# A change to a kernel

A Trainium2 kernel in raw Bass. Each change is traced through the code before it is run; then its result is given, and at the end why.

## The inputs

From the reference program:

~~~python
kernel_name = 'mk_decoder_postln_d1_seqx_r4_80d229'
~~~

The reference program's inputs, by name, type and shape:

~~~text
x: float32 [8, 512, 256]
ctx_1024: float32 [8, 1601, 256]
L0_attn_pos_phases: float32 [4096, 256]
L0_attn_Wpv: float32 [256, 256]
L0_attn_bpv: float32 [256]
L0_attn_Wk: float32 [256, 256]
L0_attn_bk: float32 [256]
L0_attn_Wkv: float32 [256, 256]
L0_attn_bkv: float32 [256]
L0_attn_Wg1: float32 [512, 256]
L0_attn_bg1: float32 [256]
L0_attn_Wg2: float32 [256, 1]
L0_attn_bg2: float32 [1]
L0_attn_Wb1: float32 [256, 128]
L0_attn_bb1: float32 [128]
L0_attn_Wb2: float32 [128, 2]
L0_attn_bb2: float32 [2]
L0_attn_ln_g: float32 [256]
L0_attn_ln_b: float32 [256]
L0_attn_Wo: float32 [256, 256]
L0_attn_bo: float32 [256]
L0_xattn_Wq: float32 [256, 256]
L0_xattn_bq: float32 [256]
L0_xattn_Wk: float32 [256, 256]
L0_xattn_bk: float32 [256]
L0_xattn_Wv: float32 [256, 256]
L0_xattn_bv: float32 [256]
L0_xattn_Wo: float32 [256, 256]
L0_xattn_bo: float32 [256]
L0_ffn_Wr: float32 [256, 8]
L0_ffn_br: float32 [8]
L0_ffn_W1: float32 [8, 256, 1024]
L0_ffn_b1: float32 [8, 1024]
L0_ffn_W2: float32 [8, 1024, 256]
L0_ffn_b2: float32 [8, 256]
~~~

## The kernel

This version passes the check below. Parts that the changes do not touch are left out, as marked.

~~~python
import math
from contextlib import ExitStack
import concourse.bass as bass
from concourse import mybir
P = 128
F32 = mybir.dt.float32
BF16 = mybir.dt.bfloat16
U32 = mybir.dt.uint32
I32 = mybir.dt.int32
ALU = mybir.AluOpType
ACT = mybir.ActivationFunctionType
AX_X = mybir.AxisListType.X
class Steps:
    def __init__(self, before):
        self.before, self.n = before, 0
    def next(self):
        self.n += 1
        return self.before + self.n
def last_user(k, buffer_of):
    same = [p for p, buf in enumerate(buffer_of) if buf == buffer_of[k]]
    before = [p for p in same if p < k]
    return (0, before[-1]) if before else (-1, same[-1])
def decoder_layer(nc, a, out):
    B, L, D = a["x"].shape
    S = a["ctxT"].shape[-1]
    S_REAL = a["S_REAL"]
    H = 16
    DH = D // H
    C = D // P
    TT = L // P
    E = a["W1"].shape[0]
    HID = a["W1"].shape[-1]
    HC = HID // P
    GH = 4
    G = H // GH
    NG = B * G
# ... lines 37 to 54 left out
    v_all = nc.dram_tensor("v_all", [B, G, P, ST * GH * DH], F32, kind="Internal").ap()
    attn_all = nc.dram_tensor("attn_all", [NG, P, L], F32, kind="Internal").ap()
    ROW = D + 2
    AT_DEST, AT_WEIGHT = D, D + 1
    TOKENS = B * L
    REGION = TOKENS + P
    NO_DEST = 4 * TOKENS
    NO_TILE = E * REGION
    TILES = 2 * TOKENS // P + E
    xs = nc.dram_tensor("xs", [E * REGION + P, ROW], F32, kind="Internal").ap()
    y_all = nc.dram_tensor("y_all", [2 * TOKENS, D], F32, kind="Internal").ap()
    x2_all = nc.dram_tensor("x2_all", [B, L, D], F32, kind="Internal").ap()
    x1_all = nc.dram_tensor("x1_all", [B, L, D], F32, kind="Internal").ap()
    with ExitStack() as top:
        def sem(name):
            return top.enter_context(nc.semaphore(name))
# ... lines 71 to 74 left out
        psum = top.enter_context(nc.psum_tensor("psum", [P, 8, 512], F32))
        sb = tensors(top)
        ident = sb("ident", [P, P])
# ... lines 78 to 87 left out
        before = sb("before", [P, P])
        ones = sb("ones", [P, P])
        dest_ids = sb("dest_ids", [P, 2, B * TT])
        region_at = sb("region_at", [P, E])
# ... lines 92 to 98 left out
        consts_loaded = sem("consts_loaded")
        N_CONSTS = 0
        consts_made = sem("consts_made")
        ident_zeroed = sem("ident_zeroed")
        derived_ready = sem("derived_ready")
        def wait_alone(eng, *waits):
            waits = [(s, n) for s, n in waits if not isinstance(n, int) or n > 0]
            for _, n in waits:
                if not isinstance(n, int):
                    eng.to_reg(n)
# ... lines 109 to 114 stand in the diff
            wg1 = sb("wg1", [P, 2 * C, D])
            wb1 = sb("wb1", [P, C, P])
            wg2_wide = sb("wg2_wide", [P, C, P])
            wb2_wide = sb("wb2_wide", [P, P])
            mcols = sb("mcols", [P, 4])
            pos = sb("pos", [P, C, L])
            turns = sb("turns", [P, C, L])
            pos_cos = sb("pos_cos", [P, C, L])
            pos_sin = sb("pos_sin", [P, C, L])
# ... lines 124 to 165 left out
            (xt_loaded0, xt_loaded1, pos_ready, trig_ready, pv_ready, kz_ready, gh_ready, bh_ready,
             gate_z_ready, kv_ready, bw_z_ready, mean_ready, var_ready, mix_out_ready, x1t_ready,
             q_ready) = (sem(n) for n in (
# ... lines 169 to 172 left out
            (phase_ready, gate_h_ready, blend_h_ready, gate_t_ready, key_trig_ready, act_abs, bexp_ready,
             bsum_r_ready, gate_rs_ready, act_ln, squares_ready, rstd_b_ready, ln_ready, rstd_ready,
             x1t_copied, q_copied) = (sem(n) for n in (
# ... lines 176 to 178 left out
            (dve_pos, dve_mix, pv_used, below_max_ready, gate_sum_ready, bsum_ready, kv_used,
             blended_ready, centred_ready, normed_ready, moments_ready, x1_ready) = (
                 sem(n) for n in ("dve_pos", "dve_mix", "pv_used", "below_max_ready",
                                  "gate_sum_ready", "bsum_ready", "kv_used", "blended_ready",
                                  "centred_ready", "normed_ready", "moments_ready", "x1_ready"))
            x_bo_ready = sem("x_bo_ready")
            dve_front, dve_end, gate_ln_ready, bsum_ln_ready, mid_ln, end_ln = (sem(n) for n in (
                "dve_front", "dve_end", "gate_ln_ready", "bsum_ln_ready", "mid_ln", "end_ln"))
            x2bo_ready, pool_split, q_split, q_stored, x1_stored, y_ready = (
                sem(n) for n in ("x2bo_ready", "pool_split", "q_split", "q_stored", "x1_stored", "y_ready"))
            consts = [
# ... lines 190 to 196 left out
                (dest_ids[:], a["dest_ids"]),
                (region_at[:], a["region_at"]),
# ... lines 199 to 203 left out
            ] + [(t[:], a[n].rearrange("(c p) d -> p c d", p=P)) for t, n in (
                (wpv, "Wpv"), (wk, "Wk"), (wkv, "Wkv"), (wo, "Wo"), (wq, "xWq"))]
            N_CONSTS = 16 * len(consts)
            DVE_FRONT, DVE_END = 29, 4
            def pipeline(eng, step):
                for c in range(2):
                    step(c, c // 2, c % 2, True, c >= 1, False)
                with eng.Fori(1, B // 2) as it:
                    for h in range(2):
# ... lines 213 to 221 stand in the diff
                    for tile, src in consts:
                        sp.dma_start(tile, src).then_inc(consts_loaded, 16)
                    def load(b, h):
                        for c in range(C):
                            sp.dma_start(xt[:, h, c, 1:L + 1], a["xT"][b, c]).then_inc(xt_loaded[h], 16)
                        sp.dma_start(xin[:, h], a["x"][b].rearrange("(t p) d -> p t d", p=P)).then_inc(xt_loaded[h], 16)
                    for h in range(2):
                        load(h, h)
                    with sp.Fori(1, B // 2) as it:
                        for h in range(2):
# ... lines 232 to 234 left out
                            load(b, h)
                @block.gpsimd
                def _(pool):
                    pool.memset(ident[:], 0.0).then_inc(ident_zeroed, 1)
# ... lines 239 to 245 left out
                    for e in range(E):
                        pool.memset(iota8[:, e:e + 1], float(e))
                    pool.wait_ge(ident_zeroed, 1)
                    pool.affine_select(out=ident[:], in_=ident[:], compare_op=ALU.not_equal, fill=1.0, base=0,
                                       pattern=[[-1, P]], channel_multiplier=1).then_inc(consts_made, 1)
                    pool.wait_ge(consts_loaded, N_CONSTS)
                    def step(c, it, h, front, mid, end):
                        if mid:
                            m, hm = c - 1, 1 - h
                            wait_alone(pool, (y_ready, m), (xt_loaded[hm], 48 * (it + h)))
                            pool.tensor_tensor(x2bo[:], xin[:, hm], rows[:, BO:BO + 1, :].to_broadcast([P, TT, D]),
                                               ALU.add).then_inc(x_bo_ready, 1)
                            pool.wait_ge(x_bo_ready, m + 1)
                            pool.tensor_tensor(x2bo[:], x2bo[:], xin[:, hm], ALU.add).then_inc(x2bo_ready, 1)
                        if end:
                            e = c - 2
                            wait_alone(pool, (x1_ready, e + 1))
                            pool.dma_start(x1_all[e].rearrange("(t p) d -> p t d", p=P), x1[:]).then_inc(x1_stored, 16)
                            wait_alone(pool, (q_stored, 16 * PARTS * e), (q_copied, e + 1))
                            pool.tensor_scalar(q_out[:, 0], q_f[:], 1.0, None, ALU.mult).then_inc(pool_split, 1)
                            pool.wait_ge(pool_split, 3 * e + 1)
                            pool.tensor_tensor(q_rest[:], q_f[:], q_out[:, 0], ALU.subtract).then_inc(pool_split, 1)
                            wait_alone(pool, (pool_split, 3 * e + 2))
                            pool.tensor_scalar(q_out[:, 1], q_rest[:], 1.0, None, ALU.mult).then_inc(pool_split, 1)
                            pool.wait_ge(pool_split, 3 * e + 3)
                            pool.tensor_tensor(q_out[:, 2], q_rest[:], q_out[:, 1], ALU.subtract).then_inc(q_split, 1)
                            wait_alone(pool, (q_split, e + 1))
                            for part in range(PARTS):
                                pool.dma_start(q_parts[part, e].rearrange("(c p) l -> p c l", p=P),
                                               q_out[:, part]).then_inc(q_stored, 16)
                    pipeline(pool, step)
# ... lines 277 to 279 left out
                def _(pe):
# ... lines 281 to 286 left out
                    def step(c, it, h, front, mid, end):
                        b, m, e = c, c - 1, c - 2
                        now = lambda k: xt[:, h, k % C, 1 - k // C:L + 1 - k // C]
                        if front:
                            pe.wait_ge(xt_loaded[h], 48 * (it + 1))
                            wait(pe, phase_ready, b)
                            project(0, wk, now, C).then_inc(kz_ready, 1)
                            wait(pe, kv_used, b)
                            project(2, wg1, now, 2 * C).then_inc(gh_ready, 1)
                            wait(pe, below_max_ready, b)
# ... lines 297 to 299 left out
                        if end:
                            if front:
                                pe.wait_ge(pv_used, b)
                            wait(pe, q_copied, e)
# ... lines 304 to 310 left out
                        if front:
# ... lines 312 to 317 left out
                            wait(pe, pv_used, b)
                            wait(pe, y_ready, e + 1)
# ... lines 320 to 323 left out
                        if mid:
                            wait(pe, rstd_b_ready, m)
# ... lines 326 to 352 left out
                def _(act):
                    def step(c, it, h, front, mid, end):
                        b, m, e = c, c - 1, c - 2
                        if front:
# ... lines 357 to 361 left out
                            wait(act, gate_z_ready, b)
# ... lines 363 to 365 left out
                            wait(act, bw_z_ready, b)
                            act.wait_ge(bh_ready, b + 1)
                            act.activation(blend_h[:], psum[:, 4], ACT.Gelu, bias=col(BB1)).then_inc(blend_h_ready, 1)
                            wait(act, gate_sum_ready, b)
# ... lines 370 to 374 left out
                            wait(act, blended_ready, b)
# ... lines 376 to 385 left out
                        if end:
                            act.wait_ge(end_ln, e + 1)
                            act.activation(rstd[:], rstd_ln[:], ACT.Exp, scale=-0.5).then_inc(rstd_ready, 1)
                        if front:
                            act.wait_ge(gate_ln_ready, b + 1)
                            act.activation(gate_rs[:], gate_ln[:], ACT.Exp, scale=-0.5).then_inc(gate_rs_ready, 1)
                            act.wait_ge(below_max_ready, b + 1)
                            act.activation(bexp[:, 0], below_max[:, 0], ACT.Exp)
                            act.activation(bexp[:, 1], below_max[:, 1], ACT.Exp, scale=-1.0).then_inc(bexp_ready, 1)
                        if mid:
                            wait(act, var_ready, m)
                            act.wait_ge(centred_ready, m + 1)
                            act.activation(squares[:], centred[:], ACT.Square).then_inc(squares_ready, 1)
                        if end:
                            wait(act, q_ready, e)
                            act.wait_ge(x1t_ready, e + 1)
                            act.activation(x1t[:], psum[:, 5:7], ACT.Copy).then_inc(x1t_copied, 1)
# ... lines 403 to 408 left out
                        if mid:
                            act.wait_ge(mid_ln, m + 1)
                            act.activation(rstd_b[:], var_ln[:], ACT.Exp, scale=-0.5).then_inc(rstd_b_ready, 1)
                        if front:
                            act.wait_ge(bsum_ln_ready, b + 1)
                            act.activation(bsum_r[:], bsum_ln[:], ACT.Exp, scale=-1.0).then_inc(bsum_r_ready, 1)
                        if mid:
                            wait(act, mix_out_ready, m)
# ... lines 417 to 421 left out
                        if end:
                            wait(act, q_split, e)
# ... lines 424 to 434 left out
                def _(v):
                    v.wait_ge(consts_loaded, N_CONSTS)
                    v.tensor_tensor(mcols[:, 1:2], col(WB2), col(WB2 + 1), ALU.subtract).then_inc(dve_pos, 1)
# ... lines 438 to 443 left out
                    v.tensor_scalar(turns[:], pos[:], 1.0 / TWO_PI, ROUND, ALU.mult, ALU.add).then_inc(dve_pos, 1)
# ... lines 445 to 447 left out
                    v.scalar_tensor_tensor(pos[:], turns[:], -TWO_PI_HI, pos[:], ALU.mult, ALU.add).then_inc(dve_pos, 1)
# ... lines 449 to 454 left out
                    v.scalar_tensor_tensor(turns[:], pos[:], -1.0, pos[:], ALU.mult, ALU.max).then_inc(pos_ready, 1)
                    v.wait_ge(trig_ready, 1)
                    def step(c, it, h, front, mid, end):
                        b, m, e = c, c - 1, c - 2
                        steps = Steps(DVE_FRONT * b)
# ... lines 460 to 469 left out
                        if front:
                            v.wait_ge(gate_t_ready, b + 1)
                            v.tensor_scalar(gate[:], gate_t[:], 0.5, 0.5, ALU.mult, ALU.add).then_inc(dve_front, 1)
                            s = steps.next()
                            wait(v, gate_rs_ready, b)
# ... lines 475 to 588 left out
        with ExitStack() as ctx:
# ... lines 590 to 607 left out
            with nc.Block() as block:
# ... lines 609 to 644 left out
                def _(act):
                    act.wait_ge(neg_bk_ready, 1)
                    with act.Fori(0, B // 2) as it:
                        for h in range(2):
# ... lines 649 to 653 left out
                            for j in range(KJ):
# ... lines 655 to 661 left out
                                act.activation(k_out[:, kb, 0], k_f[:, kb], ACT.Copy).then_inc(k_hi, 1)
# ... lines 663 to 666 left out
                def _(pool):
                    with pool.Fori(0, B // 2) as it:
                        for h in range(2):
                            b = 2 * it + h
                            for j in range(KJ):
                                kb = j % K_BUFS
                                pool.wait_ge(k_mid, KJ * b + j + 1)
                                pool.tensor_tensor(k_out[:, kb, 2], k_rest[:, kb], k_out[:, kb, 1],
                                                   ALU.subtract).then_inc(k_split, 1)
# ... lines 676 to 688 left out
                def _(v):
                    v.tensor_scalar(neg_bk[:], cols[:, XBK:XBK + C], -SCALE, None, ALU.mult).then_inc(neg_bk_ready, 1)
# ... lines 691 to 713 left out
        ffn_loaded = sem("ffn_loaded")
        with ExitStack() as ctx:
# ... lines 716 to 729 left out
            heads_loaded = (sem("heads_loaded0"), sem("heads_loaded1"))
            (pads_zeroed, scores_ready, max_ready, exp_done, inv_ready, v_scaled_ready, pv_done,
             attn_copied) = (sem(n) for n in (
                 "pads_zeroed", "scores_ready", "max_ready", "exp_done", "inv_ready", "v_scaled_ready", "pv_done",
                 "attn_copied"))
            attn_stored = (sem("attn_stored0"), sem("attn_stored1"))
# ... lines 736 to 752 left out
            with nc.Block() as block:
                @block.sync
                def _(sp):
                    def load(n, h):
                        for slot in range(len(Q_SLOTS)):
                            at = slice(slot * DH, (slot + 1) * DH)
                            qd = q_parts[Q_SLOTS[slot]].rearrange("b (g j d) l -> (b g) d j l", g=G, j=GH)[n]
                            kd = k_parts[K_SLOTS[slot]].rearrange("b (g j d) s -> (b g) d j s", g=G, j=GH)[n]
                            sp.dma_start(qst[at, h], qd).then_inc(heads_loaded[h], 16)
                            sp.dma_start(kst[at, h], kd).then_inc(heads_loaded[h], 16)
                        sp.dma_start(vst[:, h].rearrange("p t f -> p (t f)"),
                                     v_all.rearrange("b g p f -> (b g) p f")[n]).then_inc(heads_loaded[h], 16)
                    def store(n, h):
                        sp.wait_ge(attn_copied, n + 2)
                        sp.dma_start(attn_all[n], attn[:, h]).then_inc(attn_stored[h], 16)
# ... lines 768 to 858 left out
                def _(act):
                    act.wait_ge(pads_zeroed, 1)
                    act.sem_inc(exp_done, CREDIT)
                    with act.Fori(0, NG // 2) as it:
                        for tile in range(N_TILE):
# ... lines 864 to 866 left out
                            for sub in range(2):
# ... lines 868 to 870 left out
                                for i in range(2):
                                    j = 2 * sub + i
                                    last = act.activation(probs[0:r, pb, j, :], psum[0:r, 2 * sbuf + i, :], ACT.Exp,
# ... lines 874 to 879 left out
        with ExitStack() as ctx:
            sb = tensors(ctx)
            xwo = sb("xwo", [P, G, D])
            at_in = sb("at_in", [P, 2, G, L])
            x1_in = sb("x1_in", [P, 2, TT, D])
            y2 = sb("y2", [P, TT, D])
            stats2 = sb("stats2", [P, TT, 6])
            moments2 = sb("moments2", [P, TT, 2])
            rstd2_ln = sb("rstd2_ln", [P, TT])
            rstd2 = sb("rstd2", [P, TT])
            rows_out = sb("rows_out", [P, 2, 2, TT, ROW])
            x2t = sb("x2t", [P, C, L])
            x2b = sb("x2b", [P, TT, D])
            mask = sb("mask", [P, TT, E])
            slot_at = sb("slot_at", [P, TT + 1, E])
            slot_of = sb("slot_of", [P, TT, E])
            slot_own = sb("slot_own", [P, 2, TT, E])
            slot_f = sb("slot_f", [P, 2 * TT])
            slot_u = sb("slot_u", [P, 2, 2 * TT], U32)
            pad_row = sb("pad_row", [P, ROW])
# ... lines 900 to 916 left out
            gap = sb("gap", [P, TT])
            egap = sb("egap", [P, TT])
            den = sb("den", [P, TT])
            w01 = sb("w01", [P, 2, TT])
            wts = sb("wts", [P, TT, E])
            wts_t = sb("wts_t", [E, L])
            xwo_loaded = sem("xwo_loaded")
            route_loaded = (sem("route_loaded0"), sem("route_loaded1"))
            (x1bo_ready, proj_ready, y2_ready, dve_route, moments2_ready, act_ln2, rstd2_ready, x2_ready, x2t_ready,
             x2t_copied, twin_ready, logits_z_ready, logits_ready, gap_ready, egap_ready, wts_ready, wts_t_ready,
             wts_t_copied, b2_ready, acc_ready) = (sem(n) for n in (
# ... lines 928 to 970 stand in the diff
                            .then_inc(pads_stored, 16)
                    pool.dma_start(xs[NO_TILE:NO_TILE + P], pad_row[:]).then_inc(pads_stored, 16)
                    pool.wait_ge(pads_stored, 16 * (E + 1))
                    for h in range(2):
# ... lines 975 to 985 stand in the diff
                                    last = pe.matmul(psum[:, t // 2, (t % 2) * D:(t % 2 + 1) * D],
# ... lines 987 to 1149 stand in the diff
                        v.wait_ge(plan, plans.next())
                    planned(v.tensor_tensor(pad_f[:], slot_at[:, 0], own_row[:].to_broadcast([P, E]), ALU.add))
                    v.tensor_copy(pad_u[:], pad_f[:]).then_inc(pads_ready, 1)
                    planned(v.tensor_tensor(n_rows[:], slot_at[0:1, 0], region_at[0:1], ALU.subtract))
                    planned(v.tensor_scalar(n_rows[:], n_rows[:], (P - 1) / 2, 1.0 / P, ALU.add, ALU.mult))
                    planned(v.tensor_scalar(n_rows[:], n_rows[:], ROUND, None, ALU.add))
                    planned(v.tensor_scalar(n_tiles[:], n_rows[:], -ROUND, None, ALU.add))
                    planned(v.tensor_tensor_scan(ends[:], n_tiles[:], n_tiles[:], 0.0, ALU.add, ALU.bypass))
                    planned(v.tensor_scalar(skip[:], n_tiles[:], -float(P), float(REGION), ALU.mult, ALU.add))
# ... lines 1159 to 1161 left out
                    planned(v.tensor_tensor(past_skip[:], past[:],
                                            skip[:].rearrange("p (o e) -> p o e", o=1).to_broadcast(each), ALU.mult))
                    v.tensor_reduce(expert_f[:], past[:], AX_X, ALU.add)
                    planned(v.tensor_reduce(row_f[:], past_skip[:], AX_X, ALU.add))
                    planned(v.scalar_tensor_tensor(row_g[:], tile_no[:], float(P), row_f[:], ALU.mult, ALU.add))
                    v.tensor_scalar(tile_row[:], row_g[:], float(NO_TILE), None, ALU.min)
                    v.tensor_scalar(tile_expert[:], expert_f[:], float(E - 1), None, ALU.min)
        with ExitStack() as ctx:
# ... lines 1170 to 1179 left out
            rows_loaded = (sem("rows_loaded0"), sem("rows_loaded1"))
            y_scattered = (sem("y_scattered0"), sem("y_scattered1"))
            xs_t_ready, xst_copied, w1_ready, w2_ready, mm1_done, h_ready, mm2_done, y_scaled = (sem(n) for n in (
                "xs_t_ready", "xst_copied", "w1_ready", "w2_ready", "mm1_done", "h_ready", "mm2_done", "y_scaled"))
            with nc.Block() as block:
                @block.sync
                def _(sp):
                    def load(j, n, h):
                        row = sp.value_load(tile_row[0:1, j], min_val=0, max_val=NO_TILE)
                        sp.dma_start(rows_in[:, h], xs[bass.ds(row, P)]).then_inc(rows_loaded[h], 16)
                    load(slice(0, 1), 0, 0)
                    with sp.Fori(0, TILES // 2) as it:
                        for h in range(2):
                            n = 2 * it + h + 1
                            sp.wait_ge(xst_copied, n)
                            load(bass.ds(n, 1), n, 1 - h)
                @block.tensor
                def _(pe):
                    def turn(half, count):
                        pe.wait_ge(rows_loaded[half], count)
                        for k in range(C):
                            last = pe.transpose(psum[:, half, k * P:(k + 1) * P],
                                                rows_in[:, half, k * P:(k + 1) * P], ident[:])
# ... lines 1203 to 1249 left out
                def _(v):
                    def weights(j, half):
                        e = v.value_load(tile_expert[0:1, j], min_val=0, max_val=E - 1)
                        at = bass.ds(e, 1)
                        v.tensor_copy(b1[:, half], b1_cols[:, at, :].rearrange("p o c -> p (o c)"))
                        v.tensor_copy(w1[:, half], w1_all[:, at].rearrange("p o c h -> p (o c) h")).then_inc(w1_ready, 1)
                        v.tensor_copy(w2[:, half], w2_all[:, at].rearrange("p o c d -> p (o c) d")).then_inc(w2_ready, 1)
# ... lines 1257 to 1280 left out
        with ExitStack() as ctx:
# ... lines 1282 to 1290 left out
            y_loaded = (sem("y_loaded0"), sem("y_loaded1"))
            out_stored = (sem("out_stored0"), sem("out_stored1"))
            pair_ready, y3_ready, stats3_ready, moments3_ready, act_ln3, rstd3_ready, out_ready = (sem(n) for n in (
                "pair_ready", "y3_ready", "stats3_ready", "moments3_ready", "act_ln3", "rstd3_ready", "out_ready"))
            with nc.Block() as block:
# ... lines 1296 to 1344 left out
                def _(act):
                    with act.Fori(0, B // 2) as it:
                        for h in range(2):
# ... lines 1348 to 1351 left out
                            act.activation(rstd3[:, h], rstd3_ln[:], ACT.Exp, scale=-0.5).then_inc(rstd3_ready, 1)
# ... lines 1353 to 1360 left out
def kernel(**inputs):
# ... lines 1362 to 1366 left out
    B, L, D = x.shape
    S = ctx.shape[1]
# ... lines 1369 to 1376 left out
    E, TT = w[f + "W1"].shape[0], L // P
    tokens = np.arange(B * L, dtype=np.float32).reshape(B * TT, P).T
    arrays = {
        "before": np.triu(np.ones((P, P), np.float32), 1),
        "dest_ids": np.stack([tokens, tokens + B * L], axis=1),
        "region_at": np.tile(np.arange(E, dtype=np.float32) * (B * L + P), (P, 1)),
# ... lines 1383 to 1407 left out
~~~

## The check

Each version is built for the chip and then run in the instruction-level simulator with its race detector on. The run must end, and the outputs must be finite and agree with the reference within bounds. A version can fail by a data race, a semaphore race, a deadlock, NaN or inf, wrong values, a read of memory that it has not written, or a refusal by the build. The simulator fills memory that was never written with NaN and refuses most reads of bytes that still belong to an earlier tile.

## Change 1, to the kernel above

~~~diff
--- before.py
+++ after.py
@@ -109,6 +109,9 @@
             eng.wait_ge(consts_made, 1)
             for s, n in waits:
                 eng.wait_ge(s, n)
+        def wait(eng, s, n):
+            if not isinstance(n, int) or n > 0:
+                eng.wait_ge(s, n)
         with ExitStack() as ctx:
             sb = tensors(ctx)
             wpv, wk, wkv, wo, wq = (sb(n, [P, C, D]) for n in ("wpv", "wk", "wkv", "wo", "wq"))
@@ -213,9 +216,6 @@
                         step(2 * it + h, it, h, True, True, True)
                 for c in range(B, B + 2):
                     step(c, c // 2, c % 2, False, c == B, True)
-            def wait(eng, s, n):
-                if not isinstance(n, int) or n > 0:
-                    eng.wait_ge(s, n)
             with nc.Block() as block:
                 @block.sync
                 def _(sp):
@@ -928,43 +928,55 @@
                  "x1bo_ready", "proj_ready", "y2_ready", "dve_route", "moments2_ready", "act_ln2", "rstd2_ready",
                  "x2_ready", "x2t_ready", "x2t_copied", "twin_ready", "logits_z_ready", "logits_ready", "gap_ready",
                  "egap_ready", "wts_ready", "wts_t_ready", "wts_t_copied", "b2_ready", "acc_ready"))
-            ROUTE_STEPS = 28
+            NORM_STEPS, ROUTE_STEPS = 4, 24
+            def pipeline(eng, step):
+                for c in range(2):
+                    step(c, 0, c, True, c == 1)
+                with eng.Fori(1, B // 2) as it:
+                    for h in range(2):
+                        step(2 * it + h, it, h, True, True)
+                step(B, B // 2, 0, False, True)
             mask_ready, ranks_ready, slots_ready, numbered, pads_made, pads_ready, plan = (sem(n) for n in (
                 "mask_ready", "ranks_ready", "slots_ready", "numbered", "pads_made", "pads_ready", "plan"))
             scattered = (sem("scattered0"), sem("scattered1"))
             pads_stored = sem("pads_stored")
-            x2b_stored = sem("x2b_stored")
+            x2b_stored, dve_norm = sem("x2b_stored"), sem("dve_norm")
             with nc.Block() as block:
                 @block.sync
                 def _(sp):
+                    def load(b, h):
+                        sp.dma_start(at_in[:, h], attn_all.rearrange("(b g) p l -> b p g l", g=G)[b]) \
+                            .then_inc(route_loaded[h], 16)
+                        sp.dma_start(x1_in[:, h], x1_all[b].rearrange("(t p) d -> p t d", p=P)) \
+                            .then_inc(route_loaded[h], 16)
                     sp.dma_start(xwo[:], a["xWo"].rearrange("g p d -> p g d")).then_inc(xwo_loaded, 16)
-                    with sp.Fori(0, B // 2) as it:
-                        for h in range(2):
-                            b = 2 * it + h
-                            sp.wait_ge(y2_ready, 2 * it)
-                            sp.dma_start(at_in[:, h], attn_all.rearrange("(b g) p l -> b p g l", g=G)[b]) \
-                                .then_inc(route_loaded[h], 16)
-                            sp.dma_start(x1_in[:, h], x1_all[b].rearrange("(t p) d -> p t d", p=P)) \
-                                .then_inc(route_loaded[h], 16)
+                    for h in range(2):
+                        load(h, h)
+                    with sp.Fori(1, B // 2) as it:
+                        for h in range(2):
+                            sp.wait_ge(y2_ready, 2 * it + h - 1)
+                            load(2 * it + h, h)
                 @block.gpsimd
                 def _(pool):
-                    with pool.Fori(0, B // 2) as it:
-                        for h in range(2):
-                            b = 2 * it + h
+                    def step(c, it, h, front, back):
+                        if front:
                             pool.wait_ge(route_loaded[h], 32 * (it + 1))
                             pool.tensor_tensor(x1_in[:, h], x1_in[:, h],
                                                rows[:, XBO:XBO + 1, :].to_broadcast([P, TT, D]), ALU.add) \
                                 .then_inc(x1bo_ready, 1)
-                            pool.wait_ge(scattered[h], 16 * 2 * TT * it)
-                            pool.tensor_copy(rows_out[:, h, :, :, AT_DEST],
-                                             dest_ids[:, :, bass.ds(b * TT, TT)]).then_inc(numbered, 1)
-                            wait_alone(pool, (numbered, b + 1), (twin_ready, b + 1), (slots_ready, b + 1))
+                        if back:
+                            e, he = c - 1, 1 - h
+                            wait(pool, scattered[he], 16 * 2 * TT * (it - he))
+                            pool.tensor_copy(rows_out[:, he, :, :, AT_DEST],
+                                             dest_ids[:, :, bass.ds(e * TT, TT)]).then_inc(numbered, 1)
+                            wait_alone(pool, (numbered, e + 1), (twin_ready, e + 1), (slots_ready, e + 1))
                             for i in range(2):
                                 for t in range(TT):
                                     at = i * TT + t
                                     pool.indirect_dma_start(
-                                        xs, bass.IndirectOffsetOnAxis(slot_u[:, h, at:at + 1], 0),
-                                        rows_out[:, h, i, t, :], None).then_inc(scattered[h], 16)
+                                        xs, bass.IndirectOffsetOnAxis(slot_u[:, he, at:at + 1], 0),
+                                        rows_out[:, he, i, t, :], None).then_inc(scattered[he], 16)
+                    pipeline(pool, step)
                     pool.wait_ge(pads_ready, 1)
                     for e in range(E):
                         pool.indirect_dma_start(xs, bass.IndirectOffsetOnAxis(pad_u[:, e:e + 1], 0), pad_row[:], None) \
@@ -975,11 +987,10 @@
                         pool.wait_ge(scattered[h], 16 * TT * B)
                 @block.tensor
                 def _(pe):
-                    pe.wait_ge(xwo_loaded, 16)
-                    with pe.Fori(0, B // 2) as it:
-                        for h in range(2):
-                            b = 2 * it + h
-                            pe.wait_ge(y2_ready, b)
+                    def step(c, it, h, front, back):
+                        b, e, he = c, c - 1, 1 - h
+                        if front:
+                            wait(pe, y2_ready, b)
                             pe.wait_ge(route_loaded[h], 32 * (it + 1))
                             for t in range(TT):
                                 for g in range(G):
@@ -987,163 +998,175 @@
                                                      at_in[:, h, g, t * P:(t + 1) * P], xwo[:, g, :],
                                                      start=g == 0, stop=g == G - 1)
                             last.then_inc(proj_ready, 1)
-                            pe.wait_ge(x2t_copied, b)
-                            pe.wait_ge(x2_ready, b + 1)
+                        if back:
+                            wait(pe, x2t_copied, e)
+                            pe.wait_ge(x2_ready, e + 1)
                             for k in range(C):
                                 for t in range(TT):
                                     last = pe.transpose(psum[:, 2 + k, t * P:(t + 1) * P],
-                                                        rows_out[:, h, 0, t, k * P:(k + 1) * P], ident[:])
+                                                        rows_out[:, he, 0, t, k * P:(k + 1) * P], ident[:])
                             last.then_inc(x2t_ready, 1)
-                            pe.wait_ge(slots_ready, b)
-                            pe.wait_ge(x2t_copied, b + 1)
+                            wait(pe, slots_ready, e)
+                            pe.wait_ge(x2t_copied, e + 1)
                             for t in range(TT):
                                 for k in range(C):
                                     last = pe.matmul(psum[:, 4, t * E:(t + 1) * E], x2t[:, k, t * P:(t + 1) * P],
                                                      router_w[:, k, :], start=k == 0, stop=k == C - 1)
                             last.then_inc(logits_z_ready, 1)
-                            pe.wait_ge(mask_ready, b + 1)
+                            pe.wait_ge(mask_ready, e + 1)
                             pe.matmul(psum[:, 4, 64:64 + TT * E], before[:], mask[:].rearrange("p t e -> p (t e)"),
                                       start=True, stop=True)
                             pe.matmul(psum[:, 4, 128:128 + TT * E], ones[:], mask[:].rearrange("p t e -> p (t e)"),
                                       start=True, stop=True).then_inc(ranks_ready, 1)
-                            pe.wait_ge(wts_t_copied, b)
-                            pe.wait_ge(wts_ready, b + 1)
+                            wait(pe, wts_t_copied, e)
+                            pe.wait_ge(wts_ready, e + 1)
                             for t in range(TT):
                                 last = pe.transpose(psum[0:E, 5, t * P:(t + 1) * P], wts[:, t, :], ident[:])
                             last.then_inc(wts_t_ready, 1)
-                            pe.wait_ge(acc_ready, b)
-                            pe.wait_ge(wts_t_copied, b + 1)
+                            wait(pe, acc_ready, e)
+                            pe.wait_ge(wts_t_copied, e + 1)
                             for t in range(TT):
                                 last = pe.matmul(psum[:, 6 + t // 2, (t % 2) * D:(t % 2 + 1) * D],
                                                  wts_t[:, t * P:(t + 1) * P], b2_rows[:], start=True, stop=True)
                             last.then_inc(b2_ready, 1)
+                    pe.wait_ge(xwo_loaded, 16)
+                    pipeline(pe, step)
                 @block.scalar
                 def _(act):
-                    with act.Fori(0, B // 2) as it:
-                        for h in range(2):
-                            b = 2 * it + h
+                    def step(c, it, h, front, back):
+                        b, e, he = c, c - 1, 1 - h
+                        if back:
+                            wait(act, logits_z_ready, e)
+                            act.wait_ge(x2t_ready, e + 1)
+                            act.activation(x2t[:], psum[:, 2:4], ACT.Copy).then_inc(x2t_copied, 1)
+                        if front:
                             act.wait_ge(moments2_ready, b + 1)
                             act.activation(rstd2_ln[:], moments2[:, :, 1], ACT.Ln, bias=eps_col[:]).then_inc(act_ln2, 1)
                             act.wait_ge(act_ln2, b + 1)
                             act.activation(rstd2[:], rstd2_ln[:], ACT.Exp, scale=-0.5).then_inc(rstd2_ready, 1)
-                            act.wait_ge(logits_z_ready, b)
-                            act.wait_ge(x2t_ready, b + 1)
-                            act.activation(x2t[:], psum[:, 2:4], ACT.Copy).then_inc(x2t_copied, 1)
-                            act.wait_ge(scattered[h], 16 * 2 * TT * it)
+                        if back:
+                            act.wait_ge(gap_ready, e + 1)
+                            act.activation(egap[:], gap[:], ACT.Exp).then_inc(egap_ready, 1)
+                        if front:
+                            wait(act, scattered[h], 16 * 2 * TT * it)
                             act.wait_ge(x2_ready, b + 1)
                             act.activation(rows_out[:, h, 1, :, 0:D], rows_out[:, h, 0, :, 0:D], ACT.Copy) \
                                 .then_inc(twin_ready, 1)
-                            act.wait_ge(gap_ready, b + 1)
-                            act.activation(egap[:], gap[:], ACT.Exp).then_inc(egap_ready, 1)
-                            act.wait_ge(b2_ready, b)
-                            act.wait_ge(wts_t_ready, b + 1)
+                        if back:
+                            wait(act, b2_ready, e)
+                            act.wait_ge(wts_t_ready, e + 1)
                             act.activation(wts_t[:], psum[0:E, 5], ACT.Copy).then_inc(wts_t_copied, 1)
-                            act.wait_ge(acc_ready, b + 1)
-                            act.dma_start(x2_all[b].rearrange("(t p) d -> p t d", p=P), x2b[:]).then_inc(x2b_stored, 16)
+                            act.wait_ge(acc_ready, e + 1)
+                            act.dma_start(x2_all[e].rearrange("(t p) d -> p t d", p=P), x2b[:]).then_inc(x2b_stored, 16)
+                    pipeline(act, step)
                     act.wait_ge(x2b_stored, 16 * B)
                 @block.vector
                 def _(v):
-                    v.memset(pad_row[:], 0.0).then_inc(pads_made, 1)
-                    v.tensor_copy(slot_at[:, 0], region_at[:])
-                    v.wait_ge(pads_made, 1)
-                    v.memset(pad_row[:, AT_DEST:AT_DEST + 1], float(NO_DEST)).then_inc(pads_made, 1)
-                    with v.Fori(0, B // 2) as it:
-                        for h in range(2):
-                            b = 2 * it + h
-                            step = Steps(ROUTE_STEPS * b)
-                            def wide(t):
-                                return t.rearrange("p t d -> p (t d)").rearrange("p (n f) -> p n f", n=2)
+                    def wide(t):
+                        return t.rearrange("p t d -> p (t d)").rearrange("p (n f) -> p n f", n=2)
+                    def step(c, it, h, front, back):
+                        b, e, he = c, c - 1, 1 - h
+                        norms = Steps(NORM_STEPS * b)
+                        steps = Steps(ROUTE_STEPS * e)
+                        if front:
+                            wait(v, x2_ready, b)
                             v.wait_ge(x1bo_ready, b + 1)
                             v.wait_ge(proj_ready, b + 1)
                             v.tensor_tensor(wide(y2[:]), psum[:, 0:2], wide(x1_in[:, h]), ALU.add).then_inc(y2_ready, 1)
                             v.wait_ge(y2_ready, b + 1)
                             for t in range(TT):
-                                v.bn_stats(stats2[:, t], y2[:, t]).then_inc(dve_route, 1)
-                                s = step.next()
-                            wait_alone(v, (dve_route, s))
+                                v.bn_stats(stats2[:, t], y2[:, t]).then_inc(dve_norm, 1)
+                                s = norms.next()
+                            wait_alone(v, (dve_norm, s))
                             for t in range(TT):
                                 last = v.bn_aggr(moments2[:, t], stats2[:, t])
                             last.then_inc(moments2_ready, 1)
-                            v.wait_ge(x2t_ready, b)
-                            v.wait_ge(scattered[h], 16 * 2 * TT * it)
-                            v.wait_ge(moments2_ready, b + 1)
-                            v.wait_ge(rstd2_ready, b + 1)
-                            for t in range(TT):
-                                last = v.tensor_scalar(rows_out[:, h, 0, t, 0:D], y2[:, t], moments2[:, t, 0:1], rstd2[:, t:t + 1],
-                                                       ALU.subtract, ALU.mult)
-                            last.then_inc(x2_ready, 1)
-                            v.wait_ge(logits_z_ready, b + 1)
+                        if back:
+                            v.wait_ge(logits_z_ready, e + 1)
                             v.tensor_tensor(logits[:], psum[:, 4, 0:TT * E].rearrange("p (t e) -> p t e", t=TT),
                                             router_b[:].rearrange("p (o e) -> p o e", o=1).to_broadcast([P, TT, E]),
                                             ALU.add).then_inc(logits_ready, 1)
-                            wait_alone(v, (logits_ready, b + 1))
+                            wait_alone(v, (logits_ready, e + 1))
                             for t in range(TT):
                                 v.max(top8[:, t], logits[:, t]).then_inc(dve_route, 1)
-                                s = step.next()
+                                s = steps.next()
                             wait_alone(v, (dve_route, s))
                             for t in range(TT):
                                 v.max_index(top8_at[:, t], top8[:, t], logits[:, t]).then_inc(dve_route, 1)
-                                s = step.next()
+                                s_at = steps.next()
                             v.tensor_tensor(gap[:], top8[:, :, 1], top8[:, :, 0], ALU.subtract).then_inc(gap_ready, 1)
-                            v.wait_ge(dve_route, s)
+                        if front:
+                            wait(v, scattered[h], 16 * 2 * TT * it)
+                            v.wait_ge(moments2_ready, b + 1)
+                            v.wait_ge(rstd2_ready, b + 1)
+                            for t in range(TT):
+                                last = v.tensor_scalar(rows_out[:, h, 0, t, 0:D], y2[:, t], moments2[:, t, 0:1],
+                                                       rstd2[:, t:t + 1], ALU.subtract, ALU.mult)
+                            last.then_inc(x2_ready, 1)
+                        if back:
+                            v.wait_ge(dve_route, s_at)
                             v.tensor_copy(chosen[:], top8_at[:, :, 0:2]).then_inc(dve_route, 1)
-                            s = step.next()
-                            v.wait_ge(egap_ready, b + 1)
+                            s = steps.next()
+                            v.wait_ge(egap_ready, e + 1)
                             v.tensor_scalar(den[:], egap[:], 1.0, None, ALU.add).then_inc(dve_route, 1)
-                            s1 = step.next()
+                            s1 = steps.next()
                             v.wait_ge(dve_route, s)
                             for i in range(2):
                                 v.tensor_tensor(onehot[:, i],
                                                 iota8[:].rearrange("p (o e) -> p o e", o=1).to_broadcast([P, TT, E]),
                                                 chosen[:, :, i:i + 1].to_broadcast([P, TT, E]), ALU.is_equal) \
                                     .then_inc(dve_route, 1)
-                                s2 = step.next()
+                                s2 = steps.next()
                             v.wait_ge(dve_route, s2)
                             v.tensor_tensor(mask[:], onehot[:, 0], onehot[:, 1], ALU.add).then_inc(mask_ready, 1)
                             v.wait_ge(dve_route, s1)
                             v.reciprocal(w01[:, 0], den[:]).then_inc(dve_route, 1)
-                            s = step.next()
+                            s = steps.next()
                             v.wait_ge(dve_route, s)
                             v.tensor_tensor(w01[:, 1], w01[:, 0], egap[:], ALU.mult).then_inc(dve_route, 1)
-                            s = step.next()
+                            s = steps.next()
                             v.wait_ge(dve_route, s)
-                            v.tensor_copy(rows_out[:, h, :, :, AT_WEIGHT], w01[:])
+                            v.tensor_copy(rows_out[:, he, :, :, AT_WEIGHT], w01[:])
                             for i in range(2):
                                 v.tensor_tensor(weighted[:, i], onehot[:, i],
                                                 w01[:, i].rearrange("p (t o) -> p t o", o=1).to_broadcast([P, TT, E]),
                                                 ALU.mult).then_inc(dve_route, 1)
-                                s = step.next()
+                                s = steps.next()
                             v.wait_ge(dve_route, s)
                             v.tensor_tensor(wts[:], weighted[:, 0], weighted[:, 1], ALU.add).then_inc(wts_ready, 1)
-                            v.wait_ge(ranks_ready, b + 1)
+                            v.wait_ge(ranks_ready, e + 1)
                             for t in range(TT):
                                 v.tensor_tensor(slot_at[:, t + 1], slot_at[:, t],
                                                 psum[:, 4, 128 + t * E:128 + (t + 1) * E], ALU.add).then_inc(dve_route, 1)
-                                s = step.next()
+                                s = steps.next()
                                 v.wait_ge(dve_route, s)
                             v.tensor_tensor(slot_of[:], slot_at[:, 0:TT],
                                             psum[:, 4, 64:64 + TT * E].rearrange("p (t e) -> p t e", t=TT), ALU.add) \
                                 .then_inc(dve_route, 1)
-                            s = step.next()
+                            s = steps.next()
                             v.wait_ge(dve_route, s)
                             v.tensor_copy(slot_at[:, 0], slot_at[:, TT]).then_inc(dve_route, 1)
-                            step.next()
+                            steps.next()
                             for i in range(2):
                                 last = v.tensor_tensor(slot_own[:, i], onehot[:, i], slot_of[:], ALU.mult)
                             last.then_inc(dve_route, 1)
-                            s = step.next()
+                            s = steps.next()
                             v.wait_ge(dve_route, s)
                             v.tensor_reduce(slot_f[:], slot_own[:].rearrange("p i t e -> p (i t) e"), AX_X, ALU.add) \
                                 .then_inc(dve_route, 1)
-                            s = step.next()
+                            s = steps.next()
                             v.wait_ge(dve_route, s)
-                            v.tensor_copy(slot_u[:, h], slot_f[:]).then_inc(slots_ready, 1)
-                            v.wait_ge(b2_ready, b + 1)
-                            v.wait_ge(x2b_stored, 16 * b)
-                            v.tensor_tensor(x2b[:],
-                                            psum[:, 6:8].rearrange("p n (t d) -> p (n t) d", t=2),
-                                            rows_out[:, h, 0, :, 0:D], ALU.add).then_inc(acc_ready, 1)
-                            assert step.n == ROUTE_STEPS, step.n
+                            v.tensor_copy(slot_u[:, he], slot_f[:]).then_inc(slots_ready, 1)
+                            v.wait_ge(b2_ready, e + 1)
+                            wait(v, x2b_stored, 16 * e)
+                            v.tensor_tensor(x2b[:], psum[:, 6:8].rearrange("p n (t d) -> p (n t) d", t=2),
+                                            rows_out[:, he, 0, :, 0:D], ALU.add).then_inc(acc_ready, 1)
+                            assert steps.n == ROUTE_STEPS, steps.n
+                    v.memset(pad_row[:], 0.0).then_inc(pads_made, 1)
+                    v.tensor_copy(slot_at[:, 0], region_at[:])
+                    v.wait_ge(pads_made, 1)
+                    v.memset(pad_row[:, AT_DEST:AT_DEST + 1], float(NO_DEST)).then_inc(pads_made, 1)
+                    pipeline(v, step)
                     plans = Steps(0)
                     def planned(last):
                         last.then_inc(plan, 1)
~~~

### Trace

1. The hunks, in order.
- Hunks 1 and 2: `wait` moves from the first phase to the top scope, same body.
- Hunk 3: `NORM_STEPS, ROUTE_STEPS = 4, 24` replaces 28; a second `pipeline` with `front` (batch b = c) and `back` (batch e = c − 1); new semaphore `dve_norm`. SP loads two batches first, then waits `y2_ready >= 2*it+h-1`. Pool splits into front (`x1_in`, `x1bo_ready`) and back (`rows_out[:, he]`, `slot_u`, `scattered[he]`).
- Hunks 4 and 5: PE front is the projection into banks 0–1; back covers banks 2–7 for e.
- Hunk 5: ACT reordered as back `x2t`, front `rstd2`, back `egap`, front twin copy, back `wts_t` and store. DVE reordered as front `y2`/stats, back logits/top8/gap, front normalise, back routing; new `wait(v, x2_ready, b)`.

2. Counts. `bn_stats` runs TT times; banks 0–1 hold `t // 2` and `x2b` reads `psum[:, 6:8]` with t=2, so TT = 4 and `NORM_STEPS` = 4. Back increments of `dve_route`: 4 max, 4 max_index, chosen, den, 2 onehot, reciprocal, w01, 2 weighted, 4 slot_at, slot_of, copy, slot_own, reduce = 24. The assert holds. At c=0, `Steps(-24)` is built but never stepped. `s_at` is set in the back part and read only under `back`.

3. Pipeline indices. c=0: it 0, h 0, front only. c=1: it 0, h 1, e=0, he=0. Loop it=1: c=2 (e=1, he=1), c=3 (e=2, he=0). Tail: c=B, it=B/2, h=0, e=B−1, he=1. Each batch gets one front and one back, and he = e % 2 throughout.

4. SP loads. Batch b overwrites half h of `at_in` and `x1_in`, last used by batch b−2. The wait `y2_ready >= b−1` means the DVE add of batch b−2 has completed; that add followed `x1bo_ready` and `proj_ready` of b−2, so Pool and PE are done with the half. For b=2 the wait is 1. The two loads of one half share `route_loaded[h]` and readers wait for the full 32·(it+1); the next pair on that half is issued only after those readers finished. `xwo_loaded` is still awaited before PE's pipeline.

5. Pool's `scattered` count. Batch e needs the scatters of e−2 done: 128·(e//2). With `it - he`: c=1 gives 0; c=2 (it 1, he 1) gives 0 = 1//2; c=3 (it 1, he 0) gives 1 = 2//2; the tail gives B/2−1 = (B−1)//2. All agree. The waits are whole multiples of the 8 DMAs of a batch, and the next batch on that half is issued after this wait.

6. Deadlock, c=0. DVE: `x1bo_ready` 1, `proj_ready` 1, stats, `moments2_ready` 1; ACT gives `rstd2_ready` 1; DVE normalises, `x2_ready` 1; ACT twin copy, `twin_ready` 1.
c=1. PE: `y2_ready` 1, projection, transposes on `x2_ready` 1. ACT copies `x2t`; PE logits. DVE front reaches `moments2_ready` 2, then logits and `gap_ready` 1. ACT `rstd2_ready` 2, `egap_ready` 1, then waits `x2_ready` 2, which DVE gives before its routing part; DVE then makes `mask` and `wts`; PE ranks and transposes; ACT `wts_t`; PE `b2_ready`; DVE `acc_ready` 1. Pool scatters e=0 after `slots_ready` 1.
c=2. DVE needs `x1bo_ready` 3: Pool's front at c=2 comes after its back at c=1, which needs only `slots_ready` 1, given in DVE's c=1. DVE and ACT wait `scattered[0]` 128, issued by Pool at c=1. The same chain repeats for a middle trip; the tail needs `twin_ready` B, given at c=B−1. No cycle.

7. `y2`, `stats2`, `moments2`, `rstd2`. Does the add of b overwrite `y2` while the normalise of b−1 reads it? `wait(v, x2_ready, b)` closes this, and also covers the rewrite of `stats2` and `moments2` on DVE. ACT's Ln of b−1 read `moments2` before `rstd2_ready` b, which DVE awaited before that normalise. ACT rewrites `rstd2_ln` and `rstd2` after `moments2_ready` b+1, which follows the same `x2_ready` wait.

8. `rows_out[:, h, 0, :, 0:D]`, written by the normalise of b. Readers of b−2: scatters (awaited by `scattered[h]`); ACT's twin copy (the scatters waited `twin_ready`); PE transposes; DVE's `x2b` add.
The old `v.wait_ge(x2t_ready, b)` is gone. For b ≥ 1 the same step first waits `logits_z_ready >= e+1`, which follows `x2t_copied` e+1 and `x2t_ready` e+1, so the transposes of b−1 and b−2 are complete.
The `x2b` add of b−2 is the last DVE instruction of step b−1, on the same engine as the overwrite. Is its completion known to DVE? PE's `logits_z_ready` for e=b−1 does not follow `wait(pe, acc_ready, e)`, which comes later. ACT does: at step b−1 it waits `acc_ready >= b−1`, the add of b−2, and at step b it produces `x2t_copied` and `rstd2_ready` b+1, which DVE awaits before the write. That chain orders the read before the overwrite.

9. Other columns of `rows_out`. The twin copy into `[h, 1]` waits `scattered[h]` and `x2_ready` b+1. `AT_WEIGHT` of half he is written in step e+1, after DVE waited for the scatters of e−2 in step e. It is followed by later DVE work up to `slots_ready`, the neighbour order of the old code unchanged. `slot_u[:, he]` is covered by the same earlier wait.

10. Moved DVE neighbours. Four normalise instructions now sit between `gap` and `chosen`; they touch neither `top8`, `gap` nor `chosen`, and `v.wait_ge(dve_route, s_at)` still guards the `top8_at` read. `logits`, `top8`, `top8_at` of e overwrite values whose readers for e−1 were awaited through later `dve_route` counts in the previous step. `gap` of e: ACT read it for e−1 before `egap_ready` e, awaited by DVE. `egap` of e is written after `gap_ready` e+1; DVE's reads for e−1 were awaited via `dve_route` earlier.

11. PSUM. The Trainium skill, "PSUM — Partial Sum Buffer", states that two engines on one bank and quadrant collide, reads included. Banks 0–1: PE waits `y2_ready` b; DVE reads after `proj_ready`. Banks 2–3: `x2t_copied` e and `x2t_ready`. Bank 4: logits wait `slots_ready` e; ranks wait `mask_ready`, after the logits read. Bank 5: `wts_t_copied` e. Banks 6–7: `acc_ready` e. The front only overlaps with different banks. `x2t` waits `logits_z_ready` e, `wts_t` waits `b2_ready` e, `x2b` waits `x2b_stored` 16e.

12. Build. No new tiles or operands. One more semaphore; the total cannot be formed, as lines are left out. Unguarded waits in peeled steps are all positive; zero cases go through `wait`. `bass.ds(e * TT, TT)` and `x2_all[e]` now also receive plain integers. The Trainium skill does not say how `bass.ds` treats those; no printed line refuses them. In `wait_alone`, expression counts number at most three, as before.

13. Weighing. No certain fault was found. The riskiest access is the normalise into `rows_out[:, h, 0]` after the removal of the `x2t_ready` wait; `v.wait_ge(logits_z_ready, e + 1)` and `v.wait_ge(rstd2_ready, b + 1)` close it. The forecast is a pass, with a build refusal or a same-engine race as residual risks.

Verdict before the run: it passes the check (chance of passing: 80 in 100).

### Result

The version passed the check.

## Why change 1 passed

A near version failed with a data race:

~~~text
RaceCondition: Single-core race (core 0)
WRITE(y2) without proper synchronization with prior op READ(y2) which is DVE instruction #1899, but this WRITE is only synchronized with DVE instructions through #1898.
Prior Instruction I-4592 : DVE TensorScalarPtr wait:S[rstd2_ready]>=1 out=[dt.float32@rows_out_set:[[4128, 128], [1, 256]]] in=[dt.float32@y2_set:[[1024, 128], [1, 256]], dt.float32@moments2_set:[[8, 128], [1, 1]], dt.float32@rstd2_set:[[4, 128], [1, 1]]] op0=AluOpType.subtract reverse0=False op1=AluOpType.mult reverse1=False apply_transpose=False is_tensor_scalar_addr=False is_scalar_tensor_tensor=False is_tensor_tensor_scan=False negate_second_output=False 
[cut]
~~~

From that version to this one:

~~~diff
--- before.py
+++ after.py
@@ -1070,4 +1070,5 @@
                         steps = Steps(ROUTE_STEPS * e)
                         if front:
+                            wait(v, x2_ready, b)
                             v.wait_ge(x1bo_ready, b + 1)
                             v.wait_ge(proj_ready, b + 1)
~~~

The change splits each DVE step so that in the first step the normalise no longer stands far ahead of the next write of `y2`. The normalise, `v.tensor_scalar(rows_out[:, h, 0, t, 0:D], y2[:, t], ...)`, reads the single buffer `y2`, and the add of the next step overwrites it. In the kernel before the change, `v.wait_ge(logits_z_ready, b + 1)` stood between them; it reached back through `x2t_copied` and `x2t_ready` to `pe.wait_ge(x2_ready, b + 1)`.

Step c=0 now has no back part, so the add of c=1 follows the normalise directly. It waits `x1bo_ready` 2 and `proj_ready` 2, and neither follows `x2_ready` 1: PE's front waits only `y2_ready` and `route_loaded`. The near version's message shows this gap: the prior read is a DVE `TensorScalarPtr` from `y2_set` into `rows_out_set` with `wait:S[rstd2_ready]>=1`, the normalise of batch 0. The message names the write only as `WRITE(y2)`; the add is the only printed write of `y2`, and the next one after that normalise is the add of batch 1.

`wait(v, x2_ready, b)` closes it, since the last normalise instruction increments `x2_ready`. The deciding rule comes from the message: queue order on DVE does not synchronise a write with an earlier read. The Trainium skill, "VectorE: DVE Perf Modes", reports a measured same-engine hazard for read-after-write, not for this write-after-read; its effect on a chip is not run.

The trace in hindsight. The forecast was right. Step 7 decided it: it asked whether the add overwrites `y2` under the normalise and closed it with `wait(v, x2_ready, b)`. Step 13 named the `rows_out` write as riskiest; the near run points to `y2`. Step 6 is false in saying that Pool's back at c=1 needs only `slots_ready` 1: it also waits `numbered` 1 and `twin_ready` 1. Pool gives the first itself and ACT gives the second at c=0, so there is still no cycle. Step 2 inferred TT = 4 from the PSUM bank indices; `y2_set` rows of 1024 over runs of 256 agree. The pass settles the doubts on integer `bass.ds`, the semaphore total and a same-engine race in the simulator.

To carry over. When a raw Bass loop is split into front and back stages, trace the peeled first step for each single-buffered tile: a cross-engine wait that moved to the back stage may have been the only thing ordering a read before the same engine's next write.
